# A change to a kernel

A Trainium2 kernel in Tile. Each change is traced through the code before it is run; then its result is given, and at the end why.

## The inputs

The reference program's inputs, by name, type and shape:

~~~text
L0_attn_x: float32 [16, 512, 128]
L0_attn_basis: float32 [128, 128]
L0_attn_q_coeffs: float32 [32, 128]
L0_attn_k_coeffs: float32 [32, 128]
L0_attn_v_coeffs: float32 [32, 128]
L0_attn_o_coeffs: float32 [32, 128]
L0_attn_decay_logit: float32 []
L0_attn_out_scale: float32 []
L0_ffn_router_w: float32 [128, 4]
L0_ffn_router_b: float32 [4]
L0_ffn_load_balancer: float32 [4]
L0_ffn_sw_w1: float32 [128, 512]
L0_ffn_sw_w3: float32 [128, 512]
L0_ffn_sw_w2: float32 [512, 128]
L0_ffn_me_eq_w: float32 [128, 128]
L0_ffn_me_eq_b: float32 [128]
L0_ffn_me_wv: float32 [128, 128]
L0_ffn_me_bv: float32 [128]
L0_ffn_me_wo: float32 [128, 128]
L0_ffn_me_bo: float32 [128]
L0_ffn_me_c1w: float32 [128, 256]
L0_ffn_me_c1b: float32 [256]
L0_ffn_me_c2w: float32 [256, 128]
L0_ffn_me_c2b: float32 [128]
L0_ffn_ce_syn_w: float32 [128, 128]
L0_ffn_ce_syn_b: float32 [128]
L0_ffn_ce_wv: float32 [128, 128]
L0_ffn_ce_bv: float32 [128]
L0_ffn_ce_wo: float32 [128, 128]
L0_ffn_ce_bo: float32 [128]
L0_ffn_ce_n1g: float32 [128]
L0_ffn_ce_n1b: float32 [128]
L0_ffn_ce_f1w: float32 [128, 256]
L0_ffn_ce_f1b: float32 [256]
L0_ffn_ce_f2w: float32 [256, 128]
L0_ffn_ce_f2b: float32 [128]
L0_ffn_ce_n2g: float32 [128]
L0_ffn_ce_n2b: float32 [128]
L0_ffn_ce_gen_w: float32 [128, 128]
L0_ffn_ce_gen_b: float32 [128]
L0_ffn_ml_w1: float32 [128, 512]
L0_ffn_ml_b1: float32 [512]
L0_ffn_ml_w2: float32 [512, 128]
L0_ffn_ml_b2: float32 [128]
~~~

## The kernel

This version passes the check below. Lines that stand in the diff are not repeated here, as marked.

~~~python
from contextlib import ExitStack
import concourse.bass as bass
import concourse.tile as tile
from concourse import mybir
from concourse.bass import ts
from concourse.masks import make_identity
from concourse._compat import with_exitstack
F32 = mybir.dt.float32
# ... lines 9 to 16 stand in the diff
    ("me_wo_t", 128), ("me_wv_t", 128), ("me_eq_t", 128), ("me_c1w", 256),
]
MAIN = [
    ("f1w", 256), ("f2w", 256), ("ml_w1", 512),
    ("sw_w2", 512), ("c2w", 256), ("gen_w", 128), ("ml_w2", 512),
]
COLS = [
    ("me_eq_b", 1), ("me_bv", 1), ("me_bo", 1), ("c1b", 2),
    ("ce_syn_b", 1), ("ce_bv", 1), ("f1b", 2), ("ml_b1", 4),
    ("n1g", 1), ("n1b", 1), ("n2g", 1), ("n2b", 1),
]
ROWS = [
    ("router_b", 4), ("load_balancer", 4), ("decay_logit", 1), ("out_scale", 1),
    ("ce_syn_b", 128), ("ce_bo", 128), ("n1g", 128), ("n1b", 128), ("f2b", 128),
    ("c2b", 128), ("gen_b", 128), ("ml_b2", 128),
]
def width(parts):
    return sum(w for _, w in parts)
def views(t, parts):
    out, at = {}, 0
    for name, w in parts:
        out[name] = t[:, at : at + w]
        at += w
    return out
@with_exitstack
def decay_attention__plus__routed_experts(
    ctx: ExitStack,
    tc: tile.TileContext,
    x: bass.AP,
    w13: bass.AP,
    fold: bass.AP,
    main: bass.AP,
    cols: bass.AP,
    rows: bass.AP,
    out: bass.AP,
):
    nc = tc.nc
    B, T, D = x.shape
# ... lines 55 to 76 stand in the diff
    rows_sb = const.tile([P, width(ROWS)], F32, tag="rows", name="rows_sb")
    nc.scalar.dma_start(rows_sb, rows.partition_broadcast(P))
    cols_sb = const.tile([P, width(COLS)], F32, tag="cols", name="cols_sb")
    nc.sync.dma_start(cols_sb, cols)
    w13_sb = const.tile([P, 1024], F32, tag="w13", name="w13_sb")
    nc.sync.dma_start(w13_sb, w13)
    nc.scalar.dma_start(fold_sb[:, half:], fold[:, half:])
# ... lines 84 to 103 stand in the diff
        mm(pt[:32, :P], F["coef_t"][:, 32 * i : 32 * i + 32], F["basis_t"])
        t = setup.tile([32, P], F32, tag=f"{n}wT", name=f"{n}wT")
        nc.vector.tensor_copy(t, pt[:32, :P])
        wT.append(t)
    qwT, kwT, vwT, owT = wT
    qk_w = const.tile([P, P], F32, tag="qk_w", name="qk_w")
    pt = bank("qk_ps")
    mm(pt[:, :P], qwT, kwT)
    nc.vector.tensor_copy(qk_w, pt[:, :P])
    pt = bank("vo_ps")
    mm(pt[:, :P], vwT, owT)
    nc.vector.tensor_scalar(proj_w[:, :P], pt[:, :P], R["out_scale"], None, ALU.mult)
    g_w = setup.tile([P, P], F32, tag="g_w", name="g_w")
    pt = bank("g_ps")
    mm(pt[:, :P], F["ce_wv_t"], F["ce_wo"])
# ... lines 119 to 126 stand in the diff
    nc.vector.tensor_copy(bv_bc, C["ce_bv"].to_broadcast([P, P]))
    pt = bank("ub_ps")
    mm(pt[:, :P], syn_b_bc, g_w, True, False)
    mm(pt[:, :P], bv_bc, F["ce_wo"], False, True)
    u_b = const.tile([P, P], F32, tag="u_b", name="u_b")
    nc.vector.tensor_tensor(u_b, pt[:, :P], R["ce_bo"], ALU.add)
    nc.vector.tensor_tensor(u_b, u_b, R["ce_syn_b"], ALU.add)
    h2_b = const.tile([P, P], F32, tag="h2_b", name="h2_b")
    nc.gpsimd.tensor_tensor(h2_b, R["n1b"], R["f2b"], ALU.add)
    pt = bank("m1_ps")
    mm(pt[:, :256], F["me_wo_t"], F["me_c1w"])
    m1 = setup.tile([P, 256], F32, tag="m1", name="m1")
    nc.vector.tensor_copy(m1, pt[:, :256])
    pt = bank("m2_ps")
    mm(pt[:, :256], F["me_wv_t"], m1)
    m2 = setup.tile([P, 256], F32, tag="m2", name="m2")
    nc.vector.tensor_copy(m2, pt[:, :256])
    pt = bank("m3_ps")
    mm(pt[:, :256], F["me_eq_t"], m2)
    w_e1 = const.tile([P, 256], F32, tag="w_e1", name="w_e1")
    nc.vector.tensor_copy(w_e1, pt[:, :256])
    b_e1 = const.tile([P, 2], F32, tag="b_e1", name="b_e1")
    pt = bank("b1_ps")
    for i in range(2):
        mm(pt[:, i : i + 1], m2[:, ts(i, P)], C["me_eq_b"], True, False)
        mm(pt[:, i : i + 1], m1[:, ts(i, P)], C["me_bv"], False, False)
        mm(pt[:, i : i + 1], F["me_c1w"][:, ts(i, P)], C["me_bo"], False, True)
    nc.vector.tensor_tensor(b_e1, pt[:, :2], C["c1b"], ALU.add)
    sw_w2 = const.tile([P, 512], F32, tag="sw_w2h", name="sw_w2h")
    nc.gpsimd.tensor_scalar(sw_w2, M["sw_w2"], 0.5, None, ALU.mult)
    d_col = const.tile([P, 1], F32, tag="d_col", name="d_col")
    nc.scalar.activation(d_col, R["decay_logit"], AF.Tanh, scale=0.5)
    nc.vector.tensor_scalar(d_col, d_col, 0.5, 0.5, ALU.mult, ALU.add)
    exponent = setup.tile([P, NC - 2], F32, tag="exponent", name="exponent")
    for i in range(NC - 2):
        nc.gpsimd.memset(exponent[:, i : i + 1], float(P * (i + 1)))
    d_far = setup.tile([P, NC - 2], F32, tag="d_far", name="d_far")
    nc.gpsimd.tensor_tensor(d_far, d_col.to_broadcast([P, NC - 2]), exponent, ALU.pow)
    start = setup.tile([P, 2 * P], F32, tag="start", name="start")
    nc.gpsimd.memset(start, 0.0)
    nc.gpsimd.affine_select(
        out=start, in_=start, compare_op=ALU.not_equal, fill=1.0,
        base=-1, pattern=[[1, 2 * P]], channel_multiplier=-1,
    )
    powers = setup.tile([P, T], F32, tag="powers", name="powers")
    nc.vector.tensor_tensor_scan(
        powers[:, : 2 * P], d_col.to_broadcast([P, 2 * P]), start, 0.0, ALU.mult, ALU.add
    )
    for i in range(2, NC):
        nc.vector.tensor_scalar(
            powers[:, ts(i, P)], powers[:, P : 2 * P], d_far[:, i - 2 : i - 1], None, ALU.mult
        )
    decay = const.tile([P, T], F32, tag="decay", name="decay")
    pt = bank("decay_ps")
# ... lines 181 to 371 stand in the diff
    import concourse.tile as _tile
    from concourse import mybir as _mybir
    from concourse.bass_utils import run_bass_kernel_spmd as _run
    a = {k.removeprefix("L0_attn_").removeprefix("L0_ffn_"): _np.asarray(v) for k, v in inputs.items()}
    def chunks(w):
        return w.reshape(-1, P, w.shape[1]).transpose(1, 0, 2).reshape(P, -1)
    def packed(parts, **given):
        got = [given[n].reshape(-1, w) for n, w in parts]
        return _np.ascontiguousarray(_np.concatenate(got, axis=1))
    coef = _np.concatenate([a[f"{n}_coeffs"] for n in "qkvo"], axis=0)
    col = {
        n: a[k].reshape(-1, P).T
        for n, k in (
            ("me_eq_b", "me_eq_b"), ("me_bv", "me_bv"), ("me_bo", "me_bo"), ("c1b", "me_c1b"),
            ("ce_syn_b", "ce_syn_b"), ("ce_bv", "ce_bv"), ("f1b", "ce_f1b"), ("ml_b1", "ml_b1"),
            ("n1g", "ce_n1g"), ("n1b", "ce_n1b"), ("n2g", "ce_n2g"), ("n2b", "ce_n2b"),
        )
    }
    arrays = {
        "x": _np.ascontiguousarray(a["x"]),
        "w13": _np.ascontiguousarray(_np.concatenate([a["sw_w1"], a["sw_w3"]], axis=1)),
        "fold": packed(
            FOLD, basis_t=a["basis"].T, coef_t=coef.T, router_w=a["router_w"],
            ce_wv_t=a["ce_wv"].T, ce_wo=a["ce_wo"], ce_syn_t=a["ce_syn_w"].T, ce_syn=a["ce_syn_w"],
            me_wo_t=a["me_wo"].T, me_wv_t=a["me_wv"].T, me_eq_t=a["me_eq_w"].T, me_c1w=a["me_c1w"],
        ),
        "main": packed(
            MAIN, f1w=a["ce_f1w"], f2w=chunks(a["ce_f2w"]), ml_w1=a["ml_w1"],
            sw_w2=chunks(a["sw_w2"]), c2w=chunks(a["me_c2w"]), gen_w=a["ce_gen_w"], ml_w2=chunks(a["ml_w2"]),
        ),
        "cols": packed(COLS, **col),
        "rows": packed(
            ROWS, router_b=a["router_b"], load_balancer=a["load_balancer"],
            decay_logit=a["decay_logit"], out_scale=a["out_scale"],
            ce_syn_b=a["ce_syn_b"], ce_bo=a["ce_bo"], n1g=a["ce_n1g"], n1b=a["ce_n1b"],
            f2b=a["ce_f2b"], c2b=a["me_c2b"], gen_b=a["ce_gen_b"], ml_b2=a["ml_b2"],
        ),
    }
    arrays["rows"] = arrays["rows"].reshape(-1)
    nc = _bacc.Bacc("TRN2", target_bir_lowering=False, num_devices=1)
    args = [
        nc.dram_tensor(f"in_{n}_dram", v.shape, _mybir.dt.from_np(v.dtype), kind="ExternalInput").ap()
        for n, v in arrays.items()
    ]
    args.append(nc.dram_tensor("out_0_dram", a["x"].shape, _mybir.dt.float32, kind="ExternalOutput").ap())
    with _tile.TileContext(nc) as tc:
        decay_attention__plus__routed_experts(tc, *args)
    r = _run(nc, [{f"in_{n}_dram": v for n, v in arrays.items()}], core_ids=[0])
    return r.results[0]["out_0_dram"]
~~~

## The check

Each version is built for the chip and then run in the instruction-level simulator with its race detector on. The run must end, and the outputs must be finite and agree with the reference within bounds. A version can fail by a data race, a semaphore race, a deadlock, NaN or inf, wrong values, a read of memory that it has not written, or a refusal by the build. The simulator fills memory that was never written with NaN and refuses most reads of bytes that still belong to an earlier tile. Tile gives a tile its slot at its first write; tiles of one tag take their slots in the order in which the code first writes them, while other ready work may be reordered; a deadlock over slots is found when the kernel is built.

## Change 1, to the kernel above

~~~diff
--- before.py
+++ after.py
@@ -9,8 +9,15 @@
 AF = mybir.ActivationFunctionType
 ALU = mybir.AluOpType
 AX = mybir.AxisListType
+I32 = mybir.dt.int32
+U32 = mybir.dt.uint32
 P = 128
 EPS = 1e-5
+G = 2
+TS = 512
+LR = 16 * 512 + TS
+PW = P + 8
+NOWHERE = float(1 << 20)
 FOLD = [
     ("basis_t", 128), ("coef_t", 128), ("router_w", 4),
     ("ce_wv_t", 128), ("ce_wo", 128), ("ce_syn_t", 128), ("ce_syn", 128),
@@ -55,22 +62,24 @@
     NC = T // P
     NE = 4
     const = ctx.enter_context(tc.tile_pool(name="const", bufs=1))
-    setup = ctx.enter_context(tc.tile_pool(name="setup", bufs=1))
-    work = ctx.enter_context(tc.tile_pool(name="work", bufs=2))
-    tmp = ctx.enter_context(tc.tile_pool(name="tmp", bufs=3))
-    small = ctx.enter_context(tc.tile_pool(name="small", bufs=3))
     ps = ctx.enter_context(tc.tile_pool(name="ps", bufs=4, space=bass.MemoryType.PSUM))
-    ps_at = ctx.enter_context(tc.tile_pool(name="ps_at", bufs=1, space=bass.MemoryType.PSUM))
-    ps_ex = ctx.enter_context(tc.tile_pool(name="ps_ex", bufs=3, space=bass.MemoryType.PSUM))
+    phase = ctx.enter_context(ExitStack())
+    setup = phase.enter_context(tc.tile_pool(name="setup", bufs=1))
+    work = phase.enter_context(tc.tile_pool(name="work", bufs=2))
+    small = phase.enter_context(tc.tile_pool(name="small", bufs=2))
     def bank(name):
         return ps.tile([P, 512], F32, tag="mm", name=name)
+    def ybank(name):
+        return ps.tile([P, NC, D], F32, tag="y", name=name)
+    lists = tc.dram_tile([3 * LR, PW], F32, name="lists")
+    ybuf = tc.dram_tile([2 * B * T, D], F32, name="ybuf")
     def mm(o, lhsT, rhs, start=True, stop=True):
         nc.tensor.matmul(o, lhsT, rhs, start=start, stop=stop)
+    base = [const.tile([P, NC, D], F32, tag=f"base{b}", name=f"base_{b}") for b in range(B)]
     def load_x(b):
-        t = work.tile([P, NC, D], F32, tag="x", name=f"x_{b}", bufs=4)
-        nc.sync.dma_start(t, x[b].rearrange("(c p) d -> p c d", p=P))
-        return t
-    xs = {0: load_x(0)}
+        nc.sync.dma_start(base[b], x[b].rearrange("(c p) d -> p c d", p=P))
+    load_x(0)
+    load_x(1)
     fold_sb = setup.tile([P, width(FOLD)], F32, tag="fold", name="fold_sb")
     half = 3 * P + 4 + 2 * P
     nc.scalar.dma_start(fold_sb[:, :half], fold[:, :half])
@@ -84,20 +93,44 @@
     main_sb = const.tile([P, width(MAIN)], F32, tag="main", name="main_sb")
     nc.sync.dma_start(main_sb[:, :1024], main[:, :1024])
     nc.scalar.dma_start(main_sb[:, 1024:], main[:, 1024:])
-    if B > 1:
-        xs[1] = load_x(1)
+    for b in range(2, B):
+        load_x(b)
     F, M, C, R = views(fold_sb, FOLD), views(main_sb, MAIN), views(cols_sb, COLS), views(rows_sb, ROWS)
     ident = const.tile([P, P], F32, tag="ident", name="ident")
     make_identity(nc, ident)
-    neg_half = const.tile([P, NC], F32, tag="neg_half", name="neg_half")
+    neg_half = const.tile([P, 2 * NC], F32, tag="neg_half", name="neg_half")
     nc.gpsimd.memset(neg_half, -0.5)
-    earlier = const.tile([P, NC, NE, NE], F32, tag="earlier", name="earlier")
+    earlier = const.tile([P, G * NC, NE, NE], F32, tag="earlier", name="earlier")
     nc.gpsimd.memset(earlier, 1.0)
     nc.gpsimd.affine_select(
         out=earlier, in_=earlier, compare_op=ALU.is_gt, fill=0.0,
-        base=0, pattern=[[0, NC], [1, NE], [-1, NE]], channel_multiplier=0,
+        base=0, pattern=[[0, G * NC], [1, NE], [-1, NE]], channel_multiplier=0,
     )
-    proj_w = const.tile([P, 2 * P + NE], F32, tag="proj_w", name="proj_w")
+    below = const.tile([P, P], F32, tag="below", name="below")
+    nc.gpsimd.memset(below, 1.0)
+    nc.gpsimd.affine_select(
+        out=below, in_=below, compare_op=ALU.is_gt, fill=0.0,
+        base=0, pattern=[[1, P]], channel_multiplier=-1,
+    )
+    ones = const.tile([P, P], F32, tag="ones", name="ones")
+    nc.gpsimd.memset(ones, 1.0)
+    tok_i = setup.tile([P, B * NC], I32, tag="tok_i", name="tok_i")
+    nc.gpsimd.iota(tok_i, pattern=[[P, B * NC]], base=0, channel_multiplier=1)
+    tok = const.tile([P, B * NC], F32, tag="tok", name="tok")
+    nc.gpsimd.tensor_copy(tok, tok_i)
+    keep = const.tile([P, NE, 1 + G * NC], F32, tag="keep", name="keep")
+    nc.gpsimd.memset(keep, 1.0)
+    nc.gpsimd.memset(keep[:, :, 0:1], 0.0)
+    zeros = setup.tile([P, 2048], F32, tag="zeros", name="zeros")
+    nc.gpsimd.memset(zeros, 0.0)
+    yz = ybuf[B * T :, :].rearrange("(k p r) d -> k p (r d)", p=P, r=16)
+    for k in range(yz.shape[0]):
+        nc.scalar.dma_start(yz[k], zeros)
+    pad = const.tile([P, NC, PW], F32, tag="pad", name="pad")
+    nc.gpsimd.memset(pad, 0.0)
+    nc.gpsimd.memset(pad[:, :, D + NE :], NOWHERE)
+    proj_w = const.tile([P, P + NE], F32, tag="proj_w", name="proj_w")
+    u_w = const.tile([P, P], F32, tag="u_w", name="u_w")
     wT = []
     for i, n in enumerate("qkvo"):
         pt = bank(f"{n}wT_ps")
@@ -119,8 +152,8 @@
     nc.vector.tensor_copy(g_w, pt[:, :P])
     pt = bank("u_ps")
     mm(pt[:, :P], F["ce_syn_t"], g_w)
-    nc.vector.tensor_tensor(proj_w[:, P : 2 * P], pt[:, :P], F["ce_syn"], ALU.add)
-    nc.gpsimd.tensor_copy(proj_w[:, 2 * P :], F["router_w"])
+    nc.vector.tensor_tensor(u_w, pt[:, :P], F["ce_syn"], ALU.add)
+    nc.gpsimd.tensor_copy(proj_w[:, P:], F["router_w"])
     syn_b_bc = setup.tile([P, P], F32, tag="syn_b_bc", name="syn_b_bc")
     nc.vector.tensor_copy(syn_b_bc, C["ce_syn_b"].to_broadcast([P, P]))
     bv_bc = setup.tile([P, P], F32, tag="bv_bc", name="bv_bc")
@@ -181,191 +214,408 @@
     for i in range(NC):
         nc.tensor.transpose(pt[:, ts(NC - 1 - i, P)], powers[:, ts(i, P)], ident)
     nc.scalar.copy(decay, pt)
-    def moments(v, name, b):
-        st = small.tile([P, NC, 6], F32, tag="st", name=f"st_{name}_{b}")
-        mv = small.tile([P, NC, 2], F32, tag="mv", name=f"mv_{name}_{b}")
-        for c in range(NC):
-            nc.vector.bn_stats(st[:, c, :], v[:, c, :])
-        for c in range(NC):
-            nc.vector.bn_aggr(mv[:, c, :], st[:, c, :])
-        rstd = small.tile([P, NC], F32, tag="rstd", name=f"rstd_{name}_{b}")
-        nc.gpsimd.tensor_scalar(rstd, mv[:, :, 1], EPS, None, ALU.add)
-        nc.gpsimd.tensor_tensor(rstd, rstd, neg_half, ALU.pow)
-        return mv, rstd
-    def normalized(v, mv, rstd, name, b):
-        z = work.tile([P, NC, D], F32, tag=f"z_{name}", name=f"z_{name}_{b}")
-        for c in range(NC):
-            nc.vector.tensor_scalar(
-                z[:, c, :], v[:, c, :], mv[:, c, 0:1], rstd[:, c : c + 1], ALU.subtract, ALU.mult
+    def statistics(v, n, pool, name, in_loop=False):
+        st = pool.tile([P, n, 6], F32, tag=f"st{name[0]}", name=f"st_{name}")
+        mv = pool.tile([P, n, 2], F32, tag=f"mv{name[0]}", name=f"mv_{name}")
+        for c in range(n):
+            nc.vector.bn_stats(st[:, c, :], v(c))
+        if in_loop:
+            got = pool.tile([P, n], F32, tag=f"got{name[0]}", name=f"got_{name}")
+            nc.vector.tensor_copy(got, st[:, :, 0])
+        for c in range(n):
+            i = nc.vector.bn_aggr(mv[:, c, :], st[:, c, :])
+            if in_loop:
+                tc.keep_in_program_order(i)
+        ve = pool.tile([P, n], F32, tag=f"ve{name[0]}", name=f"ve_{name}")
+        nc.vector.tensor_scalar(ve, mv[:, :, 1], EPS, None, ALU.add)
+        rstd = pool.tile([P, n], F32, tag=f"rstd{name[0]}", name=f"rstd_{name}")
+        nc.gpsimd.tensor_tensor(rstd, ve, neg_half[:, :n], ALU.pow)
+        off = pool.tile([P, n], F32, tag=f"off{name[0]}", name=f"off_{name}")
+        nc.vector.scalar_tensor_tensor(off, mv[:, :, 0], -1.0, rstd, ALU.mult, ALU.mult)
+        return rstd, off
+    def normalize(o, v, n, rstd, off):
+        for c in range(n):
+            nc.scalar.activation(
+                o(c), v(c), AF.Identity, bias=off[:, c : c + 1], scale=rstd[:, c : c + 1]
             )
-        return z
     def transposed(z, name):
         pt = bank(name)
         for c in range(NC):
-            nc.tensor.transpose(pt[:, ts(c, P)], z[:, c, :], ident)
+            nc.tensor.transpose(pt[:, ts(c, P)], z[:, c, :P], ident)
         return pt
-    def route(lg, b):
-        a = [P, NC, NE, NE]
+    xnT = [const.tile([P, T], F32, tag=f"xnT{b}", name=f"xnT_{b}") for b in range(B)]
+    yT = [const.tile([P, T], F32, tag=f"yT{b}", name=f"yT_{b}") for b in range(B)]
+    vals = [const.tile([P, NC, D], F32, tag=f"vals{b}", name=f"vals_{b}") for b in range(B)]
+    def norm(g):
+        pay = work.tile([P, G * NC, PW], F32, tag="pay", name=f"pay_{g}", bufs=2)
+        v = lambda k: base[G * g + k // NC][:, k % NC, :]
+        rstd, off = statistics(v, G * NC, small, f"x_{g}")
+        normalize(lambda k: pay[:, k, :D], v, G * NC, rstd, off)
+        return pay
+    def turn(g, pay):
+        for r in range(G):
+            b = G * g + r
+            pt = transposed(pay[:, NC * r : NC * r + NC, :], f"xnT_ps_{b}")
+            nc.scalar.copy(xnT[b], pt)
+    def project(g):
+        lg = small.tile([P, G * NC, NE], F32, tag="lg", name=f"lg_{g}")
+        for r in range(G):
+            b = G * g + r
+            for h in range(NC // 2):
+                pt = bank(f"proj_ps_{b}_{h}")
+                pv = pt[:, : 2 * (P + NE)].rearrange("p (c n) -> p c n", c=2)
+                for c in range(2):
+                    mm(pv[:, c, :], xnT[b][:, ts(2 * h + c, P)], proj_w)
+                k = NC * r + 2 * h
+                nc.vector.tensor_tensor(
+                    lg[:, k : k + 2, :], pv[:, :, P:],
+                    rb.unsqueeze(1).to_broadcast([P, 2, NE]), ALU.add,
+                )
+                nc.scalar.copy(vals[b][:, 2 * h : 2 * h + 2, :], pv[:, :, :P])
+        return lg
+    def route(g, lg, pay):
+        n = G * NC
+        a = [P, n, NE, NE]
         li = lg.unsqueeze(3).to_broadcast(a)
         lj = lg.unsqueeze(2).to_broadcast(a)
-        gt = small.tile(a, F32, tag="gt", name=f"gt_{b}")
-        eq = small.tile(a, F32, tag="eq", name=f"eq_{b}")
+        gt = small.tile(a, F32, tag="gt", name=f"gt_{g}")
+        eq = small.tile(a, F32, tag="eq", name=f"eq_{g}")
         nc.vector.tensor_tensor(gt, lj, li, ALU.is_gt)
         nc.vector.tensor_tensor(eq, lj, li, ALU.is_equal)
-        nc.gpsimd.tensor_tensor(eq, eq, earlier, ALU.mult)
-        nc.gpsimd.tensor_tensor(gt, gt, eq, ALU.add)
-        rank = small.tile([P, NC, NE], F32, tag="rank", name=f"rank_{b}")
+        nc.vector.tensor_tensor(eq, eq, earlier, ALU.mult)
+        nc.vector.tensor_tensor(gt, gt, eq, ALU.add)
+        rank = small.tile([P, n, NE], F32, tag="rank", name=f"rank_{g}")
         nc.vector.tensor_reduce(rank, gt, AX.X, ALU.add)
-        first = small.tile([P, NC, NE], F32, tag="first", name=f"first_{b}")
-        second = small.tile([P, NC, NE], F32, tag="second", name=f"second_{b}")
+        first = small.tile([P, n, NE], F32, tag="first", name=f"first_{g}")
+        second = small.tile([P, n, NE], F32, tag="second", name=f"second_{g}")
         nc.vector.tensor_scalar(first, rank, 0.0, None, ALU.is_equal)
         nc.vector.tensor_scalar(second, rank, 1.0, None, ALU.is_equal)
-        l2 = small.tile([P, NC, NE], F32, tag="l2", name=f"l2_{b}")
-        nc.gpsimd.tensor_tensor(l2, lg, second, ALU.mult)
-        top = small.tile([P, 2, NC], F32, tag="top", name=f"top_{b}")
+        cin = small.tile([P, NE, 1 + n], F32, tag="cin", name=f"cin_{g}")
+        sel = cin[:, :, 1:].rearrange("p e c -> p c e")
+        nc.vector.tensor_tensor(sel, first, second, ALU.add)
+        nc.vector.tensor_copy(cin[:, :, 0:1], carry[-1])
+        run = small.tile([P, NE, 1 + n], F32, tag="run", name=f"run_{g}")
+        f = "p e c -> p (e c)"
+        nc.vector.tensor_tensor_scan(
+            run.rearrange(f), keep.rearrange(f), cin.rearrange(f), 0.0, ALU.mult, ALU.add
+        )
+        carry.append(run[:, :, n : n + 1])
+        pt = bank(f"place_ps_{g}")
+        place = pt[:, : NE * n].rearrange("p (e c) -> p e c", e=NE)
+        mm(place, below, cin[:, :, 1:], True, False)
+        mm(place, ones, run[:, :, :n], False, True)
+        where = small.tile([P, 2, n], F32, tag="where", name=f"where_{g}")
+        for i, which in enumerate((first, second)):
+            at = small.tile([P, n, NE], F32, tag=f"at{i}", name=f"at_{g}_{i}")
+            nc.vector.tensor_tensor(at, place.rearrange("p e c -> p c e"), which, ALU.mult)
+            nc.vector.tensor_reduce(where[:, i, :], at, AX.X, ALU.add)
+        idx = small.tile([P, 2, n], U32, tag="idx", name=f"idx_{g}")
+        nc.vector.tensor_copy(idx, where)
+        l2 = small.tile([P, n, NE], F32, tag="l2", name=f"l2_{g}")
+        nc.vector.tensor_tensor(l2, lg, second, ALU.mult)
+        top = small.tile([P, 2, n], F32, tag="top", name=f"top_{g}")
         nc.vector.tensor_reduce(top[:, 0, :], lg, AX.X, ALU.max)
         nc.vector.tensor_reduce(top[:, 1, :], l2, AX.X, ALU.add)
-        dif = small.tile([P, NC], F32, tag="dif", name=f"dif_{b}")
-        nc.gpsimd.tensor_tensor(dif, top[:, 0, :], top[:, 1, :], ALU.subtract)
-        th = small.tile([P, NC], F32, tag="th", name=f"th_{b}")
+        dif = small.tile([P, n], F32, tag="dif", name=f"dif_{g}")
+        nc.vector.tensor_tensor(dif, top[:, 0, :], top[:, 1, :], ALU.subtract)
+        th = small.tile([P, n], F32, tag="th", name=f"th_{g}")
         nc.scalar.activation(th, dif, AF.Tanh, scale=0.5)
-        w = work.tile([P, NC, NE], F32, tag="w", name=f"w_{b}")
-        nc.gpsimd.tensor_tensor(w, first, second, ALU.subtract)
-        nc.gpsimd.tensor_tensor(w, w, th.unsqueeze(2).to_broadcast([P, NC, NE]), ALU.mult)
-        nc.gpsimd.tensor_tensor(w, w, first, ALU.add)
-        nc.gpsimd.tensor_tensor(w, w, second, ALU.add)
-        nc.gpsimd.tensor_scalar(w, w, 0.5, None, ALU.mult)
-        return w
-    def norm_x(b):
-        s = {"x": xs.pop(b)}
-        s["xn"] = normalized(s["x"], *moments(s["x"], "x", b), "x", b)
-        return s
-    def front(b, s):
-        pt = transposed(s["xn"], f"xnT_ps_{b}")
-        xnT = work.tile([P, T], F32, tag="xnT", name=f"xnT_{b}")
-        nc.scalar.copy(xnT, pt)
-        s["xnT"] = xnT
-        pt = bank(f"y_ps_{b}")
-        mm(pt, qk_w, xnT)
-        yT = work.tile([P, T], F32, tag="yT", name=f"yT_{b}")
-        nc.scalar.copy(yT, pt)
-        s["yT"] = yT
-        vals = work.tile([P, NC, D], F32, tag="vals", name=f"vals_{b}")
-        u = tmp.tile([P, NC, D], F32, tag="u", name=f"u_{b}")
-        lg = small.tile([P, NC, NE], F32, tag="lg", name=f"lg_{b}")
+        w = small.tile([P, n, NE], F32, tag="w", name=f"w_{g}")
+        nc.vector.tensor_tensor(w, first, second, ALU.subtract)
+        nc.vector.tensor_tensor(w, w, th.unsqueeze(2).to_broadcast([P, n, NE]), ALU.mult)
+        nc.vector.tensor_tensor(w, w, sel, ALU.add)
+        nc.vector.tensor_scalar(pay[:, :, D : D + NE], w, 0.5, None, ALU.mult)
+        to = pay[:, :, D + NE :]
+        t0 = tok[:, n * g : n * g + n]
+        nc.gpsimd.tensor_copy(to[:, :, 0], t0)
+        s02 = small.tile([P, n], F32, tag="s02", name=f"s02_{g}")
+        nc.gpsimd.tensor_tensor(s02, sel[:, :, 0], sel[:, :, 2], ALU.add)
+        for e, s in ((2, sel[:, :, 0]), (3, s02)):
+            nc.vector.scalar_tensor_tensor(to[:, :, e], s, float(B * T), t0, ALU.mult, ALU.add)
+        nc.gpsimd.memset(to[:, :, 1], 0.0)
+        return idx
+    def scatter(o, src, index, n, key):
+        i = nc.gpsimd.indirect_dma_start(
+            out=o, out_offset=bass.IndirectOffsetOnAxis(ap=index, axis=0),
+            in_=src, in_offset=None, bounds_check=n - 1, oob_is_err=False,
+        )
+        tc.add_to_no_dep_group(key, i.ins)
+        tc.declare_no_dep(
+            i.ins, group=key, across_iterations=True,
+            reason="each row of the table is written once at most",
+        )
+        return i
+    def query(g):
+        for r in range(G):
+            b = G * g + r
+            pt = bank(f"q_ps_{b}")
+            mm(pt, qk_w, xnT[b])
+            nc.scalar.copy(yT[b], pt)
+    def expert1(g, pay):
+        for r in range(G):
+            b = G * g + r
+            h = work.tile([P, 2, T], F32, tag="h_e1", name=f"h_e1_{b}")
+            for i in range(2):
+                pt = bank(f"e1_ps_{b}_{i}")
+                mm(pt, w_e1[:, ts(i, P)], xnT[b])
+                nc.scalar.activation(h[:, i, :], pt, AF.Gelu, bias=b_e1[:, i : i + 1])
+            py = ybank(f"e1_y_{b}")
+            for c in range(NC):
+                for i in range(2):
+                    mm(py[:, c, :], h[:, i, ts(c, P)], M["c2w"][:, ts(i, P)], i == 0, i == 1)
+            t = work.tile([P, NC, D], F32, tag="t_e1", name=f"t_e1_{b}")
+            nc.vector.tensor_tensor(
+                t, py, R["c2b"].unsqueeze(1).to_broadcast([P, NC, D]), ALU.add
+            )
+            for c in range(NC):
+                nc.vector.scalar_tensor_tensor(
+                    base[b][:, c, :], t[:, c, :], pay[:, NC * r + c, D + 1 : D + 2],
+                    base[b][:, c, :], ALU.mult, ALU.add,
+                )
+    rb = const.tile([P, NE], F32, tag="rb", name="rb")
+    nc.vector.tensor_tensor(rb, R["router_b"], R["load_balancer"], ALU.add)
+    first_row = const.tile([P, NE, 1], F32, tag="first_row", name="first_row")
+    nc.gpsimd.memset(first_row, 0.0)
+    for e, k in ((1, NOWHERE), (2, float(LR)), (3, float(2 * LR))):
+        nc.gpsimd.memset(first_row[0:1, e, :], k)
+    carry = [first_row]
+    pay = norm(0)
+    turn(0, pay)
+    for g in range(B // G):
+        nxt = norm(g + 1) if g + 1 < B // G else None
+        lg = project(g)
+        idx = route(g, lg, pay)
+        query(g)
+        if nxt is not None:
+            turn(g + 1, nxt)
+        expert1(g, pay)
+        for k in range(G * NC):
+            for i in range(2):
+                scatter(lists, pay[:, k, :], idx[:, i, k : k + 1], 3 * LR, "lists")
+        pay = nxt
+    pt = bank("total_ps")
+    mm(pt[:, :NE], ones, carry[-1].rearrange("p e c -> p (e c)"))
+    total = const.tile([P, NE], F32, tag="total", name="total")
+    nc.vector.tensor_copy(total, pt[:, :NE])
+    size = const.tile([P, NE], F32, tag="size", name="size")
+    for e, k in ((0, 0.0), (1, NOWHERE), (2, float(LR)), (3, float(2 * LR))):
+        nc.vector.tensor_scalar(size[:, e : e + 1], total[:, e : e + 1], k, None, ALU.subtract)
+    edge_i = setup.tile([P, LR // TS], I32, tag="edge_i", name="edge_i")
+    nc.gpsimd.iota(edge_i, pattern=[[TS, LR // TS]], base=0, channel_multiplier=0)
+    edge = setup.tile([P, LR // TS], F32, tag="edge", name="edge")
+    nc.gpsimd.tensor_copy(edge, edge_i)
+    over = setup.tile([P, NE, LR // TS], F32, tag="over", name="over")
+    b2 = [P, NE, LR // TS]
+    nc.vector.tensor_tensor(
+        over, size.unsqueeze(2).to_broadcast(b2), edge.unsqueeze(1).to_broadcast(b2), ALU.is_gt
+    )
+    tiles = const.tile([P, NE + 1], F32, tag="tiles", name="tiles")
+    nc.vector.tensor_reduce(tiles[:, :NE], over, AX.X, ALU.add)
+    nc.vector.tensor_tensor(tiles[:, NE:], tiles[:, 0:1], tiles[:, 2:3], ALU.min)
+    nc.vector.tensor_tensor(tiles[:, NE:], tiles[:, NE:], tiles[:, 3:4], ALU.min)
+    info = const.tile([P, 2 * NE + 1], I32, tag="info", name="info")
+    nc.vector.tensor_copy(info[:, :NE], total)
+    nc.vector.tensor_copy(info[:, NE:], tiles)
+    phase.close()
+    def value(k, hi):
+        return nc.values_load(
+            info[0:1, k : k + 1], min_val=0, max_val=hi,
+            skip_runtime_bounds_check_because="counts of at most B T tokens",
+        )
+    for i, e in enumerate((0, 2, 3)):
+        at = value(e, i * LR + B * T)
+        nc.sync.dma_start(
+            lists[bass.ds(at, TS), :].rearrange("(p c) d -> p c d", c=NC), pad
+        )
+    nt = {e: value(NE + e, B * T // TS) for e in (0, 2, 3)}
+    joint = value(2 * NE, B * T // TS)
+    tc.strict_bb_all_engine_barrier()
+    phase2 = ctx.enter_context(ExitStack())
+    big = phase2.enter_context(tc.tile_pool(name="big", bufs=1))
+    tmp = phase2.enter_context(tc.tile_pool(name="tmp", bufs=2))
+    wide = [P, NC, D]
+    def entries(i, k, e, name):
+        xg = big.tile([P, NC, PW], F32, tag=f"xg{e}", name=f"xg_{name}")
+        nc.sync.dma_start(
+            xg, lists[bass.ds(i * TS + k * LR, TS), :].rearrange("(p c) d -> p c d", c=NC)
+        )
+        to = big.tile([P, NC], U32, tag=f"to{e}", name=f"to_{name}")
+        nc.vector.tensor_copy(to, xg[:, :, D + NE + e])
+        w = big.tile([P, NC], F32, tag=f"wg{e}", name=f"wg_{name}")
+        nc.vector.tensor_copy(w, xg[:, :, D + e])
+        pt = transposed(xg, f"xT_ps_{name}")
+        xT = big.tile([P, TS], F32, tag=f"xT{e}", name=f"xT_{name}")
+        nc.scalar.copy(xT, pt)
+        return xT, w, to
+    def put(py, bias, w, to, place, name):
+        y = big.tile(wide, F32, tag=f"y{place % 2}", name=f"y_{name}")
+        nc.gpsimd.tensor_tensor(y[:, :, 0], ones[:, :NC], ones[:, :NC], ALU.mult)
+        if bias is not None:
+            nc.vector.tensor_tensor(y, py, bias.unsqueeze(1).to_broadcast(wide), ALU.add)
+            py = y
         for c in range(NC):
-            pt = bank(f"proj_ps_{b}_{c}")
-            mm(pt[:, : 2 * P + NE], xnT[:, ts(c, P)], proj_w)
-            nc.vector.tensor_tensor(u[:, c, :], pt[:, P : 2 * P], u_b, ALU.add)
-            nc.vector.tensor_tensor(lg[:, c, :], pt[:, 2 * P : 2 * P + NE], R["router_b"], ALU.add)
-            nc.scalar.copy(vals[:, c, :], pt[:, :P])
-        s["vals"] = vals
-        nc.gpsimd.tensor_tensor(
-            lg, lg, R["load_balancer"].unsqueeze(1).to_broadcast([P, NC, NE]), ALU.add
-        )
-        wide = [P, NC, D]
-        z1 = normalized(u, *moments(u, "h", b), "h", b)
-        s["z1"] = z1
-        w = route(lg, b)
-        s["w"] = w
-        h2 = tmp.tile(wide, F32, tag="h2", name=f"h2_{b}")
-        nc.gpsimd.tensor_tensor(h2, z1, R["n1g"].unsqueeze(1).to_broadcast(wide), ALU.mult)
-        nc.gpsimd.tensor_tensor(h2, h2, h2_b.unsqueeze(1).to_broadcast(wide), ALU.add)
-        s["h2"] = h2
-        acc = work.tile(wide, F32, tag="acc", name=f"acc_{b}")
-        for e, n in ((1, "c2b"), (2, "gen_b"), (3, "ml_b2")):
-            wb = tmp.tile(wide, F32, tag="wb", name=f"wb_{b}_{e}")
-            nc.gpsimd.tensor_tensor(
-                wb, R[n].unsqueeze(1).to_broadcast(wide),
-                w[:, :, e : e + 1].to_broadcast(wide), ALU.mult,
-            )
-            nc.gpsimd.tensor_tensor(acc, s["x"] if e == 1 else acc, wb, ALU.add)
-        s["acc"] = acc
-    def back(b, s):
-        xnT, yT, vals, w, acc = s["xnT"], s["yT"], s["vals"], s["w"], s["acc"]
-        h2T = work.tile([P, T], F32, tag="h2T", name=f"h2T_{b}")
-        h_e0 = work.tile([P, 4, T], F32, tag="h_e0", name=f"h_e0_{b}")
-        h_e1 = work.tile([P, 2, T], F32, tag="h_e1", name=f"h_e1_{b}")
-        h_e2 = work.tile([P, 2, T], F32, tag="h_e2", name=f"h_e2_{b}")
-        h_e3 = work.tile([P, 4, T], F32, tag="h_e3", name=f"h_e3_{b}")
-        def gated(i):
-            pa, pb = bank(f"a_ps_{b}_{i}"), bank(f"b_ps_{b}_{i}")
-            mm(pa, w13_sb[:, ts(i, P)], xnT)
-            mm(pb, w13_sb[:, ts(4 + i, P)], xnT)
-            th = tmp.tile([P, T], F32, tag="tanh", name=f"tanh_{b}_{i}")
-            nc.scalar.activation(th, pa, AF.Tanh, scale=0.5)
-            nc.vector.scalar_tensor_tensor(th, th, 1.0, pa, ALU.add, ALU.mult)
-            nc.vector.tensor_tensor(h_e0[:, i, :], th, pb, ALU.mult)
-        def hidden(o, wt, rhs, func, bias, name):
-            pt = bank(name)
-            mm(pt, wt, rhs)
-            nc.scalar.activation(o, pt, func, bias=bias)
-        def e3_hidden(i):
-            hidden(h_e3[:, i, :], M["ml_w1"][:, ts(i, P)], xnT, AF.Gelu, C["ml_b1"][:, i : i + 1], f"e3_ps_{b}_{i}")
-        gated(0)
-        pt = transposed(s["z1"], f"z1T_ps_{b}")
-        nc.scalar.activation(h2T, pt, AF.Identity, bias=C["n1b"], scale=C["n1g"])
-        gated(1)
-        for i in range(2):
-            hidden(h_e2[:, i, :], M["f1w"][:, ts(i, P)], h2T, AF.Relu, C["f1b"][:, i : i + 1], f"f1_ps_{b}_{i}")
-        gated(2)
-        pt = bank(f"f2_ps_{b}")
-        for c in range(NC):
-            for i in range(2):
-                mm(pt[:, ts(c, P)], h_e2[:, i, ts(c, P)], M["f2w"][:, ts(i, P)], i == 0, i == 1)
-        v = tmp.tile([P, NC, D], F32, tag="v", name=f"v_{b}")
-        flat = "p c d -> p (c d)"
-        nc.vector.tensor_tensor(v.rearrange(flat), pt, s["h2"].rearrange(flat), ALU.add)
-        of_v = moments(v, "v", b)
-        if b + 2 < B:
-            xs[b + 2] = load_x(b + 2)
-        gated(3)
-        z2 = normalized(v, *of_v, "v", b)
-        nxt = norm_x(b + 1) if b + 1 < B else None
-        for i in range(2):
-            hidden(h_e1[:, i, :], w_e1[:, ts(i, P)], xnT, AF.Gelu, b_e1[:, i : i + 1], f"e1_ps_{b}_{i}")
+            nc.scalar.activation(y[:, c, :], py[:, c, :], AF.Copy, scale=w[:, c : c + 1])
+        seen = tmp.tile([P, NC], F32, tag="seen", name=f"seen_{name}")
+        last = nc.gpsimd.tensor_tensor(seen, y[:, :, 0], w, ALU.mult)
+        with tc.issue_after(last.ins):
+            for c in range(NC):
+                scatter(ybuf, y[:, c, :], to[:, c : c + 1], 2 * B * T, "ybuf")
+    def gated(h, i, xT, name):
+        pa, pb = bank(f"a_ps_{name}_{i}"), bank(f"b_ps_{name}_{i}")
+        mm(pa, w13_sb[:, ts(i, P)], xT)
+        mm(pb, w13_sb[:, ts(4 + i, P)], xT)
+        th = tmp.tile([P, TS], F32, tag="tanh", name=f"tanh_{name}_{i}")
+        nc.scalar.activation(th, pa, AF.Tanh, scale=0.5)
+        nc.vector.scalar_tensor_tensor(th, th, 1.0, pa, ALU.add, ALU.mult)
+        nc.vector.tensor_tensor(h[:, i, :], th, pb, ALU.mult)
+    def hidden(o, wt, rhs, func, bias, name):
+        pt = bank(name)
+        mm(pt, wt, rhs)
+        nc.scalar.activation(o, pt, func, bias=bias)
+    def outputs(py, h, wt, n, chunks):
+        for c in chunks:
+            for i in range(n):
+                mm(py[:, c, :], h[:, i, ts(c, P)], wt[:, ts(i, P)], i == 0, i == n - 1)
+    class Expert0:
+        def __init__(s, i, name):
+            s.name = f"e0_{name}"
+            s.xT, s.w, s.to = entries(i, 0, 0, s.name)
+            s.h = big.tile([P, 4, TS], F32, tag="h_e0", name=f"h_{s.name}")
+        def gate(s, i):
+            gated(s.h, i, s.xT, s.name)
+        def end(s):
+            py = ybank(f"y_ps_{s.name}")
+            outputs(py, s.h, sw_w2, 4, range(NC))
+            put(py, None, s.w, s.to, 0, s.name)
+    class Expert2:
+        def __init__(s, i, name):
+            s.name = f"e2_{name}"
+            s.xT, s.w, s.to = entries(i, 1, 2, s.name)
+        def first(s):
+            pu = ybank(f"u_ps_{s.name}")
+            for c in range(NC):
+                mm(pu[:, c, :], s.xT[:, ts(c, P)], u_w)
+            u = big.tile(wide, F32, tag="uv", name=f"u_{s.name}")
+            nc.vector.tensor_tensor(u, pu, u_b.unsqueeze(1).to_broadcast(wide), ALU.add)
+            v = lambda c: u[:, c, :]
+            z = lambda c: s.z1[:, c, :]
+            s.z1 = big.tile(wide, F32, tag="z", name=f"z1_{s.name}")
+            normalize(z, v, NC, *statistics(v, NC, tmp, f"u_{s.name}", True))
+            s.h2 = big.tile(wide, F32, tag="h2", name=f"h2_{s.name}")
+            nc.gpsimd.tensor_tensor(s.h2, s.z1, R["n1g"].unsqueeze(1).to_broadcast(wide), ALU.mult)
+            nc.gpsimd.tensor_tensor(s.h2, s.h2, h2_b.unsqueeze(1).to_broadcast(wide), ALU.add)
+        def turn1(s):
+            pt = transposed(s.z1, f"z1T_ps_{s.name}")
+            s.h2T = big.tile([P, TS], F32, tag="h2T", name=f"h2T_{s.name}")
+            nc.scalar.activation(s.h2T, pt, AF.Identity, bias=C["n1b"], scale=C["n1g"])
+            s.f = big.tile([P, 2, TS], F32, tag="h_e2", name=f"h_{s.name}")
+        def ff(s, i):
+            hidden(s.f[:, i, :], M["f1w"][:, ts(i, P)], s.h2T, AF.Relu, C["f1b"][:, i : i + 1], f"f1_ps_{s.name}_{i}")
+        def second(s):
+            pf = ybank(f"f2_ps_{s.name}")
+            outputs(pf, s.f, M["f2w"], 2, range(NC))
+            vt = big.tile(wide, F32, tag="uv", name=f"v_{s.name}")
+            nc.vector.tensor_tensor(vt, pf, s.h2, ALU.add)
+            v = lambda c: vt[:, c, :]
+            z = lambda c: s.z2[:, c, :]
+            s.z2 = big.tile(wide, F32, tag="z", name=f"z2_{s.name}")
+            normalize(z, v, NC, *statistics(v, NC, tmp, f"v_{s.name}", True))
+        def turn2(s):
+            pt = transposed(s.z2, f"z2T_ps_{s.name}")
+            s.z2T = big.tile([P, 1, TS], F32, tag="h2T", name=f"z2T_{s.name}")
+            nc.scalar.activation(s.z2T[:, 0, :], pt, AF.Identity, bias=C["n2b"], scale=C["n2g"])
+        def end(s):
+            py = ybank(f"y_ps_{s.name}")
+            outputs(py, s.z2T, M["gen_w"], 1, range(NC))
+            put(py, R["gen_b"], s.w, s.to, 2, s.name)
+    class Expert3:
+        def __init__(s, i, name):
+            s.name = f"e3_{name}"
+            s.xT, s.w, s.to = entries(i, 2, 3, s.name)
+            s.h = big.tile([P, 4, TS], F32, tag="h_e3", name=f"h_{s.name}")
+        def hid(s, i):
+            hidden(s.h[:, i, :], M["ml_w1"][:, ts(i, P)], s.xT, AF.Gelu, C["ml_b1"][:, i : i + 1], f"e3_ps_{s.name}_{i}")
+        def begin(s):
+            s.py = ybank(f"y_ps_{s.name}")
+        def out(s, chunks):
+            outputs(s.py, s.h, M["ml_w2"], 4, chunks)
+        def end(s):
+            put(s.py, R["ml_b2"], s.w, s.to, 1, s.name)
+    with tc.For_i(0, joint, 1, iteration_sync="reg_based") as i:
+        a, b, c = Expert0(i, "j"), Expert2(i, "j"), Expert3(i, "j")
+        a.gate(0)
+        b.first()
+        for k in range(1, 4):
+            a.gate(k)
+        c.hid(0)
+        c.hid(1)
+        b.turn1()
+        c.hid(2)
+        b.ff(0)
+        b.ff(1)
+        c.hid(3)
+        b.second()
+        a.end()
+        c.begin()
+        c.out((0, 1))
+        b.turn2()
+        c.out((2, 3))
+        c.end()
+        b.end()
+    with tc.For_i(joint, nt[0], 1, iteration_sync="reg_based") as i:
+        a = Expert0(i, "r")
+        for k in range(4):
+            a.gate(k)
+        a.end()
+    with tc.For_i(joint, nt[2], 1, iteration_sync="reg_based") as i:
+        b = Expert2(i, "r")
+        b.first()
+        b.turn1()
+        b.ff(0)
+        b.ff(1)
+        b.second()
+        b.turn2()
+        b.end()
+    with tc.For_i(joint, nt[3], 1, iteration_sync="reg_based") as i:
+        c = Expert3(i, "r")
+        for k in range(4):
+            c.hid(k)
+        c.begin()
+        c.out(range(NC))
+        c.end()
+    phase2.close()
+    tc.strict_bb_all_engine_barrier()
+    fin = ctx.enter_context(tc.tile_pool(name="fin", bufs=2))
+    yv = ybuf.rearrange("(k b c p) d -> b p k c d", k=2, b=B, p=P)
+    def scored(b):
+        ya = fin.tile([P, 2, NC, D], F32, tag="ya", name=f"ya_{b}", bufs=3)
+        for k in range(2):
+            nc.sync.dma_start(ya[:, k], yv[b, :, k])
         sc = []
         for j in range(NC):
             n = (j + 1) * P
             pt = bank(f"sc_ps_{b}_{j}")
-            mm(pt[:, :n], xnT[:, ts(j, P)], yT[:, :n])
-            t = work.tile([P, n], F32, tag=f"sc{j}", name=f"sc_{b}_{j}")
+            mm(pt[:, :n], xnT[b][:, ts(j, P)], yT[b][:, :n])
+            t = fin.tile([P, n], F32, tag=f"sc{j}", name=f"sc_{b}_{j}")
             nc.vector.tensor_tensor(t, pt[:, :n], decay[:, T - n :], ALU.mult)
             sc.append(t)
-            e3_hidden(j)
-        pt = transposed(z2, f"z2T_ps_{b}")
-        z2T = work.tile([P, T], F32, tag="z2T", name=f"z2T_{b}")
-        nc.scalar.activation(z2T, pt, AF.Identity, bias=C["n2b"], scale=C["n2g"])
-        if nxt is not None:
-            front(b + 1, nxt)
-        at = ps_at.tile([P, T], F32, tag="at", name=f"at_{b}")
+        s = fin.tile([P, NC, D], F32, tag="s", name=f"s_{b}")
+        nc.gpsimd.tensor_tensor(s, ya[:, 0], ya[:, 1], ALU.add)
+        nc.gpsimd.tensor_tensor(s, s, base[b], ALU.add)
+        return sc, s
+    def retrieved(b, sc, s):
+        at = ybank(f"at_{b}")
         for c in range(NC):
             for j in range(c, NC):
-                mm(at[:, ts(c, P)], sc[j][:, ts(c, P)], vals[:, j, :], j == c, j == NC - 1)
-        af = acc.rearrange(flat)
-        nc.vector.tensor_tensor(af, at, af, ALU.add)
-        last = [
-            [(h_e0[:, i, :], sw_w2[:, ts(i, P)]) for i in range(4)],
-            [(h_e1[:, i, :], M["c2w"][:, ts(i, P)]) for i in range(2)],
-            [(z2T, M["gen_w"])],
-            [(h_e3[:, i, :], M["ml_w2"][:, ts(i, P)]) for i in range(4)],
-        ]
-        for c in range(NC):
-            pe = ps_ex.tile([P, T], F32, tag="ex", name=f"ex_{b}_{c}")
-            for e in range(NE):
-                n = len(last[e])
-                for i, (h, wt) in enumerate(last[e]):
-                    mm(pe[:, ts(e, P)], h[:, ts(c, P)], wt, i == 0, i == n - 1)
-            for e in range(NE):
-                nc.vector.scalar_tensor_tensor(
-                    acc[:, c, :], pe[:, ts(e, P)], w[:, c, e : e + 1], acc[:, c, :], ALU.mult, ALU.add
-                )
-        nc.sync.dma_start(out[b].rearrange("(c p) d -> p c d", p=P), acc)
-        return nxt
-    s = norm_x(0)
-    front(0, s)
+                mm(at[:, c, :], sc[j][:, ts(c, P)], vals[b][:, j, :], j == c, j == NC - 1)
+        o = fin.tile([P, NC, D], F32, tag="o", name=f"o_{b}")
+        nc.vector.tensor_tensor(o, at, s, ALU.add)
+        nc.scalar.dma_start(out[b].rearrange("(c p) d -> p c d", p=P), o)
+    cur = scored(0)
     for b in range(B):
-        s = back(b, s)
+        nxt = scored(b + 1) if b + 1 < B else None
+        retrieved(b, *cur)
+        cur = nxt
 def kernel(**inputs):
     import numpy as _np
     import concourse.bacc as _bacc
~~~

### Trace

1. Hunks in order.
- Constants: `G`, `TS=512`, `LR=16*512+TS=8704`, `PW=136`, `NOWHERE=2^20`.
- Pools: `ps` has tags `mm` and `y`, four buffers each. `setup`, `work` and `small` move into a closable `phase`. DRAM tiles `lists` [3*LR, 136] and `ybuf` [2BT, 128] are new. `base[b]` holds x.
- Setup: `below`, `ones`, `tok`, `keep`, `zeros` and `pad` are new, the upper half of `ybuf` is zeroed, and `proj_w` is split into `proj_w` and `u_w`.
- Body: batches are routed in pairs, tokens are scattered to three expert lists, four runtime loops run the experts and scatter to `ybuf`, and a final phase does attention and sums.

2. PSUM. `mm` is [P,512] F32, one 2 KiB bank; `y` is [P,4,128], also one. 4 + 4 = 8 banks, exactly the PSUM.

3. SBUF, in bytes per partition. `yz` takes 2048 rows per k, and `LR` names 16*512, so B=16, T=512, NC=4.
- `const`: base, xnT, yT and vals are 4*32768 = 131072. The rest is main 9728, rows 4136, w13 4096, pad 2176, sw_w2 2048, decay 2048, w_e1 1024, eight 512-byte tiles (ident, earlier, below, ones, u_w, qk_w, u_b, h2_b) 4096, proj_w 528, tok 256, keep 144, and small ones 232. That is 30512, so 161584; rounding each tile to 32 bytes gives about 161824.
- Phase one: setup 23224 (zeros 8192, fold 5648), work 8704+8192+4096 = 20992, small 2*2976 = 5952. With rounding the total is about 212192.
- Phase two: big is xg 6528, to and wg 192, xT 6144, y0/y1 4096, h_e0 8192, h_e3 8192, h_e2 4096, and uv/z/h2/h2T 8192: 45632. tmp is 2*2592 = 5184. Total about 212640.
- The Trainium skill gives about 208 KiB usable, 212992. Both phases fit, the second by a few hundred bytes at most. A few hidden constants could exceed that, so this stays a small open risk.

4. Are list positions right? `first_row` puts 0, 2^20, 8704, 17408 in partition 0 only. `cin[:, e, 0]` is the carry, and the scan computes `run = keep*run + cin` over 36 values; `keep` is 0 at each expert's first column, so experts do not leak into each other. `run[:, :, k]` is the carry plus the first k columns. `below[p,m]` is 1 where m-p>0, so `mm(place, below, ...)` counts lower partitions; `mm(place, ones, run[:, :, :n])` adds all earlier chunks and the base. For the first pair, chunk 0, partition 0, expert 2: 0 + 8704. Positions are unique and exact in fp32. The carry for g+1 is `run[:, :, 8]`; with two buffers the old slot lives until it is copied into the new `cin`. For the last g it is read by `total_ps` before `phase.close()`. Closed.

5. Expert 1 positions start at 2^20, above `bounds_check=3*LR-1=26111`, and `oob_is_err=False` drops them. Expert 1 is computed densely in `expert1` and added into `base[b]`. `norm(g+1)` reads the next pair's base, not this one. Closed.

6. Is every byte of a scattered row written? `pay[:, :, :D]` comes from `normalize`, D..D+3 from `w`, and D+4..D+7 from `to` columns 0, 2, 3 and the memset of column 1. Yes, all 136, and the scatters depend on those writers.

7. Output slots. Expert 0 goes to t; expert 2 to t, plus BT if 0 is chosen; expert 3 to t, plus BT if 0 or 2 is chosen. Pairs: {0,1} fills slot 0; {0,2} and {0,3} fill both; {1,2} and {1,3} fill slot 0; {2,3} fills both. Slot 0 is always written once. Slot 1 may be missing, and `yz[k]` (k=0..3, 2048 rows each) zeroes all 8192 rows. No unwritten read in `ya`.

8. List tails. `total` includes the base offset; `at` for the third list is at most 17408+8192, and 512 more is 26112 = 3*LR, inside. `tiles` counts edges 0,512,...,8192 below `size`, so it is the ceiling; 8192 gives 16. The last tile reads at most 511 rows past the count, all covered by `pad`. Pad rows carry weight 0 and destination 2^20, dropped at 16383. With xn=0 the normalization keeps EPS, so no NaN arises. Closed.

9. Could the pad overwrite, or be overwritten by, a scatter? It is an ordinary DMA to `lists`, outside the no-dep group, so Tile's tracking orders it after the scatters. Group members write distinct rows, which the declared reason states truthfully. How the builder carries the group is not printed; no line contradicts the claim. The same holds for `ybuf`: the zeroing DMA is outside its group and precedes the loops, and `yv` reads after them and a barrier.

10. Loops. `joint` is the minimum of the three counts; the remaining loops run joint..nt[e], possibly zero trips. Tags in the joint body: `y0` is written by `a.end()`, then by `b.end()`, which waits for a's scatters, issued earlier in code. `z`: z1 is read by `turn1` and `h2` before z2 is written in `second`. `uv`: u's readers precede v. `h2T`: both `ff` calls precede `turn2`. `y` bank order is u, f2, a, c, b; each reader follows in code, so no slot cycle exists.

11. In `put`, GpSimd writes `y[:, :, 0]` first, then Vector and/or Scalar overwrite it, then `seen` reads it before the scatters under `issue_after`. GpSimd touches only SBUF. The scatters also read other columns of y; Tile tracks those reads against the ACT writes. Closed for the printed lines; the `reg_based` reset itself is unseen.

12. Operand rules. `at` multiplies one PSUM operand (`place`) with one SBUF operand, legal for VectorE. GpSimd operands (`seen`, `s02`, `h2`, pow) are all in SBUF. `py[:, c, :]` is read by ScalarE with a [P,1] scale. Matmul groups in one bank close one after another (`py[:, c, :]`, i inner), so a later start cannot break an open sum; the place pair covers one region in order.

13. Entry layout. `(p c) d` gives xg[p,c] = row 4p+c; `transposed` sends chunk c to columns ts(c), `outputs` returns chunk c on partition p, and `to[:, c]` matches. Biases are added before scaling by w; expert 0's 0.5 stays in `sw_w2`.

14. Final phase. `sc` has two buffers and `ya` three; `scored(b+1)` runs before `retrieved(b)`, so two live sets suffice. `s` sums both slots and `base`, and `at` uses `vals` and `decay` with the old indices. The values agree.

15. Weighing. No certain fault was found. Open risks are the few hundred bytes of SBUF slack and the semaphores of the register-based loops with grouped scatters. The riskiest new access is the read of `lists` in the last tile; `lists[bass.ds(at, TS), :]` written from `pad` closes it. The forecast is a pass.

Verdict before the run: it passes the check (chance of passing: 70 in 100).

### Result

The version passed the check. It also gave the right result on a Trainium2 chip.

## Why change 1 passed

A near version was refused by the build:

~~~text
AssertionError: tensor_tensor on nc.gpsimd: an integer mult needs in0, in1 and out of one dtype, got dt.float32, dt.float32 and dt.uint32 (neuron-cc: NCC_EBIR028 "Integer TensorTensor operation mult requires matching dtypes for all operands"); convert first, or use nc.vector.tensor_tensor
  line 660, in kernel: decay_attention__plus__routed_experts(tc, *args)
  line 537, in decay_attention__plus__routed_experts: a, b, c = Expert0(i, "j"), Expert2(i, "j"), Expert3(i, "j")
  line 474, in __init__: s.xT, s.w, s.to = entries(i, 0, 0, s.name)
  line 439, in entries: nc.gpsimd.tensor_tensor(to, xg[:, :, D + NE + e], ones[:, :NC], ALU.mult)
~~~

From that version to this one (the hunks that bear on the fault; 8 others are left out):

~~~diff
--- before.py
+++ after.py
@@ -434,14 +440,15 @@
             xg, lists[bass.ds(i * TS + k * LR, TS), :].rearrange("(p c) d -> p c d", c=NC)
         )
+        to = big.tile([P, NC], U32, tag=f"to{e}", name=f"to_{name}")
+        nc.vector.tensor_copy(to, xg[:, :, D + NE + e])
         w = big.tile([P, NC], F32, tag=f"wg{e}", name=f"wg_{name}")
         nc.vector.tensor_copy(w, xg[:, :, D + e])
-        to = big.tile([P, NC], U32, tag=f"to{e}", name=f"to_{name}")
-        nc.gpsimd.tensor_tensor(to, xg[:, :, D + NE + e], ones[:, :NC], ALU.mult)
         pt = transposed(xg, f"xT_ps_{name}")
         xT = big.tile([P, TS], F32, tag=f"xT{e}", name=f"xT_{name}")
         nc.scalar.copy(xT, pt)
         return xT, w, to
-    def put(py, bias, w, to, e, name):
-        y = tmp.tile(wide, F32, tag="y", name=f"y_{name}")
+    def put(py, bias, w, to, place, name):
+        y = big.tile(wide, F32, tag=f"y{place % 2}", name=f"y_{name}")
+        nc.gpsimd.tensor_tensor(y[:, :, 0], ones[:, :NC], ones[:, :NC], ALU.mult)
         if bias is not None:
             nc.vector.tensor_tensor(y, py, bias.unsqueeze(1).to_broadcast(wide), ALU.add)
~~~

The near version broke at the destination column of `entries`. It is stored as F32 in `xg[:, :, D + NE + e]`, but the scatter takes its indices from `to`, a U32 tile.

The near version converted inside a multiply on GpSimd: `nc.gpsimd.tensor_tensor(to, xg[:, :, D + NE + e], ones[:, :NC], ALU.mult)`. The build refused it at exactly that line, reached from `Expert0(i, "j")`: two float32 inputs with a uint32 output count as an integer mult, which needs one dtype throughout. That rule comes from the message.

Here `nc.vector.tensor_copy(to, xg[:, :, D + NE + e])` converts instead. The same form stands in `nc.vector.tensor_copy(idx, where)`. The values in `to` are rows of `ybuf`, at most 16383 with B=16 and T=512, or the pad's 2^20, all exact in fp32. The multiplies left on GpSimd in `put`, into `y[:, :, 0]` and `seen`, are F32 throughout.

The refusal ended the near build there, so nothing of that version was run. The printed hunks also move `y` from `tmp` to `big` and add a GpSimd write of `y[:, :, 0]`, and eight hunks are not printed. Whether those edits were needed is unclear.

The trace in hindsight. The forecast was right. No step in it fails. Step 12 decided operand legality, but it checked memory spaces and not the dtypes of GpSimd's inputs and outputs, and no step examined the conversion into `to`, which is what the near build refused. Steps 8 and 13 closed the list and layout risks; recounted, 17408+8192+512 = 26112 = 3*LR, and the second phase totals 212640 bytes against about 208 KiB.

Step 3 took B=16 and T=512 from `LR`, and step 9's group behaviour and step 11's `reg_based` reset rested on unseen builder code. The pass settles the space doubt and the simulator's view of the groups and loops. The separate chip run gave the right result, without showing each ordering necessary.

To carry over. When a change computes indices in float and needs them as integers, check the dtypes of both inputs and the output of each GpSimd `tensor_tensor`, not only their memory: a mult from float32 into uint32 is refused, while a Vector `tensor_copy` converts.
